# Attention score stage: a deeper ring for the off-window mask and fewer waits in the VectorE mask step

A Trainium2 kernel in raw Bass, reviewed for correctness before it was run.

## The reference

~~~python
import numpy as np
import jax
import jax.numpy as jnp
def _softmax(x, axis=-1):
    return jax.nn.softmax(x, axis=axis)
def _gelu(x):
    return jax.nn.gelu(x, approximate=True)
def _silu(x):
    return jax.nn.silu(x)
def _sigmoid(x):
    return jax.nn.sigmoid(x)
def _layernorm(x, axis=-1, eps=1e-05):
    m = jnp.mean(x, axis=axis, keepdims=True)
    v = jnp.var(x, axis=axis, keepdims=True)
    return (x - m) / jnp.sqrt(v + eps)
def _scatter_add(tgt, idx, src, axis=0):
    return tgt.at[idx].add(src)
def _segment_sum(src, seg, n):
    return jax.ops.segment_sum(src, seg, n)
kernel_name = 'mk_gnn_resnorm_d4_gnn_r32_473abb'
def setup_inputs(seed: int=0):
    np.random.seed(seed)
    _w = jnp.asarray
    def _rec_inputs():
        import jax
        import jax.numpy as jnp
        _gk = jax.random.key(seed)
        x = -0.0006008 + 1.001 * jax.random.normal(jax.random.fold_in(_gk, 1), (3125, 256), jnp.float32)
        src = jax.random.randint(jax.random.fold_in(_gk, 2), (50000,), 0, 3125, jnp.int32)
        dst = jax.random.randint(jax.random.fold_in(_gk, 3), (50000,), 0, 3125, jnp.int32)
        _o = jnp.argsort(dst, stable=True)
        src = src[_o]
        dst = dst[_o]
        edge_type_20 = jax.random.randint(jax.random.fold_in(_gk, 13), (50000,), 0, 20, jnp.int32)
        edge_type_8 = jax.random.randint(jax.random.fold_in(_gk, 14), (50000,), 0, 8, jnp.int32)
        edge_weight1 = jax.random.uniform(jax.random.fold_in(_gk, 15), (50000, 1), jnp.float32, 0.0, 0.999998)
        node_type_4 = jax.random.randint(jax.random.fold_in(_gk, 16), (3125,), 0, 4, jnp.int32)
        return (x, src, dst, edge_type_20, edge_type_8, edge_weight1, node_type_4)
    x, src, dst, edge_type_20, edge_type_8, edge_weight1, node_type_4 = _rec_inputs()
    def _L0_gnn_setup():
        import jax, jax.numpy as jnp
        import numpy as np
        N_NODES = 10000
        N_EDGES = 10000
        NUM_RELS = 20
        IN_FEAT = 256
        OUT_FEAT = 256
        key = jax.random.key(seed)
        k1, k2, k3, k4, k5, k6 = jax.random.split(key, 6)
        h = jax.random.normal(k1, (N_NODES, IN_FEAT), dtype=jnp.float32)
        gain = float(np.sqrt(2.0))
        limit = gain * float(np.sqrt(6.0 / (IN_FEAT + OUT_FEAT)))
        weight = jax.random.uniform(k2, (NUM_RELS, IN_FEAT, OUT_FEAT), dtype=jnp.float32, minval=-limit, maxval=limit)
        norm = jax.random.uniform(k3, (N_EDGES, 1), dtype=jnp.float32)
        edge_src = jax.random.randint(k4, (N_EDGES,), 0, N_NODES, dtype=jnp.int32)
        edge_dst = jax.random.randint(k5, (N_EDGES,), 0, N_NODES, dtype=jnp.int32)
        rel_type = jax.random.randint(k6, (N_EDGES,), 0, NUM_RELS, dtype=jnp.int32)
        return {'h': h, 'weight': weight, 'norm': norm, 'edge_src': edge_src, 'edge_dst': edge_dst, 'rel_type': rel_type}
    _L0_gnn_all = _L0_gnn_setup()
    _L0_gnn_in = {k: v for k, v in _L0_gnn_all.items() if k in ('weight',)}
    del _L0_gnn_all
    def _L1_gnn_setup():
        import jax, jax.numpy as jnp
        import numpy as np
        N_NODES = 10000
        N_EDGES = 10000
        D = 256
        key = jax.random.key(seed)
        k_x, k_w, k_m, k_s, k_d = jax.random.split(key, 5)
        x = jax.random.normal(k_x, (N_NODES, D), dtype=jnp.float32)
        W = jax.random.normal(k_w, (D, D), dtype=jnp.float32)
        M = jax.random.normal(k_m, (D, D), dtype=jnp.float32)
        edge_src = jax.random.randint(k_s, (N_EDGES,), 0, N_NODES, dtype=jnp.int64)
        edge_dst = jax.random.randint(k_d, (N_EDGES,), 0, N_NODES, dtype=jnp.int64)
        return {'x': x, 'W': W, 'M': M, 'edge_src': edge_src, 'edge_dst': edge_dst}
    _L1_gnn_all = _L1_gnn_setup()
    _L1_gnn_in = {k: v for k, v in _L1_gnn_all.items() if k in ('W', 'M')}
    del _L1_gnn_all
    def _L2_gnn_setup():
        import jax, jax.numpy as jnp
        import numpy as np
        N_NODES = 625
        N_EDGES = 10000
        IN_DIM = 256
        OUT_DIM = 256
        N_HEADS = 4
        D_K = OUT_DIM // N_HEADS
        N_NTYPES = 4
        N_RELS = 8
        SQRT_DK = float(np.sqrt(D_K))
        def _typed_matmul(x, W, node_type):
            all_t = jnp.einsum('ni,tio->tno', x, W)
            return all_t[node_type, jnp.arange(x.shape[0])]
        key = jax.random.key(seed)
        ks = jax.random.split(key, 12)
        xav = lambda k, shape, fan: jax.random.normal(k, shape, jnp.float32) * (1.0 / np.sqrt(fan))
        return {'h': jax.random.normal(ks[0], (N_NODES, IN_DIM), jnp.float32), 'k_linears': xav(ks[1], (N_NTYPES, IN_DIM, OUT_DIM), IN_DIM), 'q_linears': xav(ks[2], (N_NTYPES, IN_DIM, OUT_DIM), IN_DIM), 'v_linears': xav(ks[3], (N_NTYPES, IN_DIM, OUT_DIM), IN_DIM), 'a_linears': xav(ks[4], (N_NTYPES, OUT_DIM, OUT_DIM), OUT_DIM), 'relation_att': xav(ks[5], (N_RELS, N_HEADS, D_K, D_K), D_K), 'relation_msg': xav(ks[6], (N_RELS, N_HEADS, D_K, D_K), D_K), 'relation_pri': jnp.ones((N_RELS, N_HEADS), jnp.float32), 'skip': jnp.ones((N_NTYPES,), jnp.float32), 'node_type': jax.random.randint(ks[7], (N_NODES,), 0, N_NTYPES), 'etype': jnp.sort(jax.random.randint(ks[8], (N_EDGES,), 0, N_RELS)), 'row_idx': jax.random.randint(ks[9], (N_EDGES,), 0, N_NODES), 'col_idx': jax.random.randint(ks[10], (N_EDGES,), 0, N_NODES)}
    _L2_gnn_all = _L2_gnn_setup()
    _L2_gnn_in = {k: v for k, v in _L2_gnn_all.items() if k in ('k_linears', 'q_linears', 'v_linears', 'a_linears', 'relation_att', 'relation_msg', 'relation_pri', 'skip')}
    del _L2_gnn_all
    def _L3_gnn_setup():
        import jax, jax.numpy as jnp
        import numpy as np
        N_NODES = 3125
        N_EDGES = 50000
        HIDDEN = 256
        N_LAYERS = 2
        key = jax.random.key(seed)
        k = jax.random.split(key, 7)
        x = jax.random.normal(k[0], (N_NODES, HIDDEN), dtype=jnp.float32)
        edge_index = jax.random.randint(k[1], (2, N_EDGES), 0, N_NODES, dtype=jnp.int64)
        s = 1.0 / np.sqrt(HIDDEN)
        W = jax.random.uniform(k[2], (N_LAYERS, HIDDEN, HIDDEN), jnp.float32, -s, s)
        b = jax.random.uniform(k[3], (N_LAYERS, HIDDEN), jnp.float32, -s, s)
        resW = jax.random.uniform(k[4], (HIDDEN, HIDDEN), jnp.float32, -s, s)
        resb = jax.random.uniform(k[5], (HIDDEN,), jnp.float32, -s, s)
        return {'x': x, 'edge_index': edge_index, 'W': W, 'b': b, 'resW': resW, 'resb': resb}
    _L3_gnn_all = _L3_gnn_setup()
    _L3_gnn_in = {k: v for k, v in _L3_gnn_all.items() if k in ('W', 'b', 'resW', 'resb')}
    del _L3_gnn_all
    return {'x': x, 'src': src, 'dst': dst, 'edge_type_20': edge_type_20, 'edge_type_8': edge_type_8, 'edge_weight1': edge_weight1, 'node_type_4': node_type_4, 'L0_gnn_weight': _L0_gnn_in['weight'], 'L1_gnn_W': _L1_gnn_in['W'], 'L1_gnn_M': _L1_gnn_in['M'], 'L2_gnn_k_linears': _L2_gnn_in['k_linears'], 'L2_gnn_q_linears': _L2_gnn_in['q_linears'], 'L2_gnn_v_linears': _L2_gnn_in['v_linears'], 'L2_gnn_a_linears': _L2_gnn_in['a_linears'], 'L2_gnn_relation_att': _L2_gnn_in['relation_att'], 'L2_gnn_relation_msg': _L2_gnn_in['relation_msg'], 'L2_gnn_relation_pri': _L2_gnn_in['relation_pri'], 'L2_gnn_skip': _L2_gnn_in['skip'], 'L3_gnn_W': _L3_gnn_in['W'], 'L3_gnn_b': _L3_gnn_in['b'], 'L3_gnn_resW': _L3_gnn_in['resW'], 'L3_gnn_resb': _L3_gnn_in['resb']}
def reference(x, src, dst, edge_type_20, edge_type_8, edge_weight1, node_type_4, L0_gnn_weight, L1_gnn_W, L1_gnn_M, L2_gnn_k_linears, L2_gnn_q_linears, L2_gnn_v_linears, L2_gnn_a_linears, L2_gnn_relation_att, L2_gnn_relation_msg, L2_gnn_relation_pri, L2_gnn_skip, L3_gnn_W, L3_gnn_b, L3_gnn_resW, L3_gnn_resb):
    import jax
    import jax.numpy as jnp
    def _L0_gnn_ref(h, weight, norm, edge_src, edge_dst, rel_type):
        import jax, jax.numpy as jnp
        import numpy as np
        N_NODES = 10000
        N_EDGES = 10000
        NUM_RELS = 20
        IN_FEAT = 256
        OUT_FEAT = 256
        h_all = jnp.einsum('ni,rio->nro', h, weight)
        msg = h_all[edge_src, rel_type] * norm
        agg = jax.ops.segment_sum(msg, edge_dst, num_segments=h.shape[0])
        return jax.nn.relu(agg)
    def _L1_gnn_ref(x, W, M, edge_src, edge_dst):
        import jax, jax.numpy as jnp
        import numpy as np
        N_NODES = 10000
        N_EDGES = 10000
        D = 256
        self_term = x @ W
        msg = x @ M
        agg = jax.ops.segment_sum(msg[edge_src], edge_dst, num_segments=x.shape[0])
        return jax.nn.relu(self_term + agg)
    def _L2_gnn_ref(h, k_linears, q_linears, v_linears, a_linears, relation_att, relation_msg, relation_pri, skip, node_type, etype, row_idx, col_idx):
        import jax, jax.numpy as jnp
        import numpy as np
        N_NODES = 625
        N_EDGES = 10000
        IN_DIM = 256
        OUT_DIM = 256
        N_HEADS = 4
        D_K = OUT_DIM // N_HEADS
        N_NTYPES = 4
        N_RELS = 8
        SQRT_DK = float(np.sqrt(D_K))
        def _typed_matmul(x, W, node_type):
            all_t = jnp.einsum('ni,tio->tno', x, W)
            return all_t[node_type, jnp.arange(x.shape[0])]
        n = h.shape[0]
        k = _typed_matmul(h, k_linears, node_type).reshape(n, N_HEADS, D_K)
        q = _typed_matmul(h, q_linears, node_type).reshape(n, N_HEADS, D_K)
        v = _typed_matmul(h, v_linears, node_type).reshape(n, N_HEADS, D_K)
        q_att = jnp.einsum('nhd,rhde->rnhe', q, relation_att)
        v_msg = jnp.einsum('nhd,rhde->rnhe', v, relation_msg)
        aw_q_edge = q_att[etype, col_idx]
        msg_edge = v_msg[etype, row_idx]
        attn_score = jnp.sum(aw_q_edge * k[row_idx], axis=-1)
        score = attn_score * (relation_pri[etype] / SQRT_DK)
        m = jax.ops.segment_max(score, col_idx, num_segments=n)
        ex = jnp.exp(score - m[col_idx])
        denom = jax.ops.segment_sum(ex, col_idx, num_segments=n)
        alpha = ex / denom[col_idx]
        agg = jax.ops.segment_sum(alpha[..., None] * msg_edge, col_idx, num_segments=n)
        agg = agg.reshape(n, OUT_DIM)
        out = _typed_matmul(agg, a_linears, node_type)
        out = jax.nn.sigmoid(skip)[node_type][:, None] * out
        return out
    def _L3_gnn_ref(x, edge_index, W, b, resW, resb):
        import jax, jax.numpy as jnp
        import numpy as np
        N_NODES = 3125
        N_EDGES = 50000
        HIDDEN = 256
        N_LAYERS = 2
        N = x.shape[0]
        loop = jnp.arange(N, dtype=edge_index.dtype)
        src = jnp.concatenate([edge_index[0], loop])
        dst = jnp.concatenate([edge_index[1], loop])
        ew = jnp.ones(src.shape[0], dtype=x.dtype)
        deg = jax.ops.segment_sum(ew, dst, num_segments=N)
        dis = jnp.where(deg > 0, jax.lax.rsqrt(jnp.where(deg > 0, deg, 1.0)), 0.0)
        norm = dis[src] * ew * dis[dst]
        for l in range(W.shape[0]):
            x_res = x
            h = x @ W[l]
            msg = norm[:, None] * h[src]
            agg = jax.ops.segment_sum(msg, dst, num_segments=N) + b[l]
            x = jax.nn.relu(agg + x_res @ resW + resb)
        return x
    edge_index = jnp.stack([src, dst])
    x = _layernorm(x + _L0_gnn_ref(x, L0_gnn_weight, edge_weight1, src, dst, edge_type_20), axis=-1)
    x = _layernorm(x + _L1_gnn_ref(x, L1_gnn_W, L1_gnn_M, src, dst), axis=-1)
    x = _layernorm(x + _L2_gnn_ref(x, L2_gnn_k_linears, L2_gnn_q_linears, L2_gnn_v_linears, L2_gnn_a_linears, L2_gnn_relation_att, L2_gnn_relation_msg, L2_gnn_relation_pri, L2_gnn_skip, node_type_4, edge_type_8, src, dst), axis=-1)
    x = _layernorm(x + _L3_gnn_ref(x, edge_index, L3_gnn_W, L3_gnn_b, L3_gnn_resW, L3_gnn_resb), axis=-1)
    return x
_drawn_inputs = setup_inputs
def setup_inputs(seed=0):
    import zlib
    import numpy as np
    out = dict(_drawn_inputs(seed))
    spreads = {'L2_gnn_relation_pri': (1.0, 0.2), 'L2_gnn_skip': (1.0, 0.6)}
    factors = {}
    for name, (base, spread) in spreads.items():
        noise = np.random.default_rng([zlib.crc32(name.encode()), seed]).standard_normal(out[name].shape)
        drawn = base * np.exp(spread * noise) if base else spread * noise
        out[name] = jnp.asarray(drawn.astype(out[name].dtype))
    for name, factor in factors.items():
        out[name] = (out[name] * factor).astype(out[name].dtype)
    return out
~~~

## The kernel before

This version passed the check below.

Parts that the change does not touch are left out, as marked.

~~~python
from contextlib import ExitStack
import concourse.bass as bass
from concourse import mybir
F32 = mybir.dt.float32
I32 = mybir.dt.int32
BF16 = mybir.dt.bfloat16
ALU = mybir.AluOpType
ACT = mybir.ActivationFunctionType
AX = mybir.AxisListType
P = 128
NODES = 3125
EDGES = 50000
D = 256
HEADS = 4
DK = D // HEADS
RELS20 = 20
RELS8 = 8
NTYPES = 4
SQRT_DK = 8.0
EPS = 1e-5
NT = -(-NODES // P)
LAST = NODES - (NT - 1) * P
ROWS = NT * P
EP = 125
EJ = EDGES // EP
SLOTS = 16
GROUP = 2
TILES = (EDGES + NT * (GROUP * P - 1)) // (GROUP * P) * GROUP
CHUNK = 4
CHUNKS = SLOTS // CHUNK
GROUPS = CHUNK // GROUP
assert TILES % (2 * CHUNK) == 0
ACCW = D + HEADS
REC = 8
F_ROW20, F_SRC, F_ROW8, F_DST, F_WEIGHT = range(5)
NO_DST = 255.0
BIG = 3.0e38
# ... lines 38 to 42 left out
def sems(ctx, nc, stage, *names):
    return [ctx.enter_context(nc.semaphore(f"{stage}_{n}")) for n in names]
# ... lines 45 to 65 left out
def sort_and_relation_table(nc, m, a):
    with ExitStack() as ctx:
        def sb(name, shape, dt=F32):
            return ctx.enter_context(nc.sbuf_tensor(name, shape, dt))
# ... lines 70 to 101 left out
        HG = GROUPS20 // 2
        BEFORE_TOTALS = 4
        table = m.table20.rearrange("(n r) d -> n (r d)", r=RELS20)
        SG = 8
        NG = EJ // SG
# ... lines 107 to 143 left out
        def _(act):
            def load(t):
                nc.scalar.activation(xs[:, 0, :], window(m.x, t), ACT.Copy).then_inc(xs_ready, 1)
            def node_tile(t, first, last):
                act.wait_ge(turned, t + 1)
                if not first:
                    act.wait_ge(product, t * GROUPS20)
                nc.scalar.activation(xt[:, 0, :, :], bank(m, 6, 0, D).rearrange("p (k n) -> p k n", k=2),
                                     ACT.Copy).then_inc(xt_ready, 1)
                if not last:
                    load(t + 1)
                for g in range(GROUPS20):
                    if not first and g % HG == 0:
                        act.wait_ge(stored[g // HG], t * 16)
                    act.wait_ge(product, t * GROUPS20 + g + 1)
# ... lines 159 to 167 left out
        def _(pe):
            def node_tile(t, first):
# ... lines 170 to 174 left out
                for g in range(GROUPS20):
                    if g >= 6:
                        pe.wait_ge(emptied, t * GROUPS20 + g - 5)
                    elif not first and g == 0:
                        pe.wait_ge(emptied, t * GROUPS20)
                    for k in (0, 1):
# ... lines 181 to 193 left out
        def _(dve):
# ... lines 195 to 232 left out
            step(nc.vector.tensor_tensor_scan(small[:, 3, 1:NT + 1], small[:, 2, 0:NT], small[:, 2, 0:NT], 0.0, ALU.add, ALU.max))
            step(nc.vector.scalar_tensor_tensor(sm(4), sm(3), float(P), bank(m, 7, 0, NT)[0:EP, :], ALU.mult, ALU.add))
            step(nc.vector.tensor_tensor(sm(5), sm(4), sm(1), ALU.subtract))
            step(nc.vector.tensor_scalar(sm(6), sm(5), -1.0, None, ALU.add))
            step(nc.vector.tensor_tensor(count[:, :, :], count[:, :, :],
                                         small[0:EP, 6, 0:NT].rearrange("p (b o) -> p b o", o=1).to_broadcast([EP, NT, EJ]), ALU.add))
            step(nc.vector.tensor_tensor(count[:, :, :], count[:, :, :], onehot[:, :, :], ALU.mult))
            step(nc.vector.tensor_reduce(pos[:, :], count[:, :, :].rearrange("p b j -> p j b"), AX.X, ALU.add))
            step(nc.vector.tensor_copy(fld_i(fld, 0), pos[:, :]))
            step(nc.vector.tensor_single_scalar(fld_i(fld, 2), fld_i(fld, 0), 7, op=ALU.logical_shift_right))
            step(nc.vector.tensor_single_scalar(fld_i(fld, 3), fld_i(fld, 0), P - 1, op=ALU.bitwise_and))
            step(nc.vector.tensor_copy(fld[:, 0, :], fld_i(fld, 3)))
            step(nc.vector.tensor_copy(pos[:, :], fld_i(fld, 2)))
            step(nc.vector.scalar_tensor_tensor(pos[:, :], fld[:, 0, :], float(TILES), pos[:, :], ALU.mult, ALU.add))
            done = steps[0]
            def stage(g, b, first):
                if not first:
                    dve.wait_ge(scattered[b], (g - b) * (SG * 8))
                    dve.wait_ge(chain, done)
                nc.vector.tensor_copy(slots[:, b, :], pos[:, bass.ds(g * SG, SG)]).then_inc(staged, 1)
                nc.vector.tensor_copy(rows[:, b, :, :], rec[:, bass.ds(g * SG, SG), :]).then_inc(staged, 1)
            stage(0, 0, True)
            stage(1, 1, True)
            with dve.Fori(1, NG // 2, 1) as pair:
                for b in (0, 1):
                    stage(pair * 2 + b, b, False)
            step(nc.vector.memset(tiles_f[:, :], -1.0))
            for b in range(NT):
                step(nc.vector.tensor_scalar(cmp[:, :], m.tile_ids[0:1, :], small[0:1, 3, b:b + 1], None, ALU.is_ge))
                step(nc.vector.tensor_tensor(tiles_f[:, :], tiles_f[:, :], cmp[:, :], ALU.add))
            step(nc.vector.tensor_copy(m.win[0:1, :], tiles_f[:, :]))
    with ExitStack() as ctx:
        back, = sems(ctx, nc, "sorted", "records_back")
        block = ctx.enter_context(nc.Block())
        @block.sync
        def _(sp):
            for s in m.spent:
                sp.sem_clear(s)
            sp.dma_start(m.rec[:, :, :], m.records.rearrange("(p t) f -> p t f", p=P)).then_inc(back, 16)
            sp.wait_ge(back, 16)
def fld_i(fld, k):
    return fld[:, k, :].bitcast(I32)
def edge_buffers(ctx, nc, m, stage):
    m.g = ctx.enter_context(nc.sbuf_tensor(f"{stage}_g", [P, SLOTS, ACCW], F32))
    m.onehot = ctx.enter_context(nc.sbuf_tensor(f"{stage}_onehot", [P, SLOTS, P], F32))
    m.dst_bc = ctx.enter_context(nc.sbuf_tensor(f"{stage}_dst_bc", [P, 2, CHUNK * P], F32))
    m.gather_stages += 1
def slot_gathered(eng, m, s, c, j):
    k = c * CHUNK + j
    before = 16 * -(-(TILES - k) // SLOTS) * (m.gather_stages - 1)
    eng.wait_ge(m.gathered[k], (s - c) * (16 // CHUNKS) + (before + 16))
def stage_records(act, nc, m, t, c, field, used, ready):
    act.wait_ge(used, t + CHUNK)
    act.wait_ge(used, 1)
    nc.scalar.activation(m.rows_i[:, c, :], m.rec[:, bass.ds(t, CHUNK), field], ACT.Copy)
    nc.scalar.activation(m.chunk[:, c, :, :], m.rec[:, bass.ds(t, CHUNK), :], ACT.Copy).then_inc(ready, 1)
def gather_all(pool, m, table, staged):
    def step(s, c, live):
        if live(0):
            pool.wait_ge(staged, s + 1)
            pool.sem_inc(m.tick, 1)
            for j in range(CHUNK):
                pool.indirect_dma_start(
                    out=m.g[:, c * CHUNK + j, 0:D], out_offset=None, in_=table,
                    in_offset=bass.IndirectOffsetOnAxis(ap=m.rows_i[:, c, j:j + 1], axis=0)
                ).then_inc(m.gathered[c * CHUNK + j], 16)
    over_chunks(pool, step, 0)
def windows_of(eng, m, t):
    return [eng.value_load(m.win[0:1, bass.ds(t + g * GROUP, 1)], min_val=0, max_val=NT - 1) for g in range(GROUPS)]
def over_chunks(eng, step, lag):
    total = TILES // CHUNK
    turns = total // CHUNKS
    exists = lambda s: lambda d: 0 <= s - d < total
    assert lag <= CHUNKS
    for s in range(CHUNKS):
        step(s, s, exists(s))
    with eng.Fori(1, turns, 1) as turn:
        for c in range(CHUNKS):
            step(turn * CHUNKS + c, c, lambda d: True)
    for s in range(turns * CHUNKS, total + lag):
        step(s, s % CHUNKS, exists(s))
def aggregate_edges(nc, m, stage, table, field, weighted=False, count=False):
    width = D + 1 if count else D
    BANKS = 8
    with ExitStack() as ctx:
        edge_buffers(ctx, nc, m, stage)
        multiplied, onehot_ready, added, staged = sems(
            ctx, nc, stage, "multiplied", "onehot_ready", "added", "staged")
        block = ctx.enter_context(nc.Block())
        @block.gpsimd
        def _(pool):
            gather_all(pool, m, table, staged)
        @block.scalar
        def _(act):
            over_chunks(act, lambda s, c, live: live(0) and stage_records(
                act, nc, m, s * CHUNK, c, field, multiplied, staged), 0)
        @block.tensor
        def _(pe):
            pe.sem_inc(multiplied, SLOTS)
            def step(s, c, live):
                if live(0):
                    pe.wait_ge(onehot_ready, s + 1)
                    for j in range(CHUNK):
                        k = c * CHUNK + j
                        if j % GROUP == 0:
                            pe.wait_ge(added, s * GROUPS + j // GROUP + 1)
                        slot_gathered(pe, m, s, c, j)
                        pe.matmul(bank(m, k // GROUP % BANKS, 0, width), m.onehot[:, k, :], m.g[:, k, 0:width],
                                  start=(j % GROUP == 0), stop=(j % GROUP == GROUP - 1)).then_inc(multiplied, 1)
            over_chunks(pe, step, 0)
        @block.vector
        def _(dve):
            if count:
                nc.vector.memset(m.g[:, :, D:D + 1], 1.0).then_inc(added, BANKS)
            else:
                dve.sem_inc(added, BANKS)
            def onehots(s, c):
                dve.wait_ge(staged, s + 1)
                for j in range(CHUNK):
                    rec = m.chunk[:, c, j, :]
                    out = m.onehot[:, c * CHUNK + j, :]
                    if weighted:
                        ins = nc.vector.tensor_scalar(out, m.cols[:, :], rec[:, F_DST:F_DST + 1],
                                                      rec[:, F_WEIGHT:F_WEIGHT + 1], ALU.is_equal, ALU.mult)
                    else:
                        ins = nc.vector.tensor_scalar(out, m.cols[:, :], rec[:, F_DST:F_DST + 1], None, ALU.is_equal)
                ins.then_inc(onehot_ready, 1)
            def add(s, c):
                wins = windows_of(dve, m, s * CHUNK)
                for g in range(GROUPS):
                    dve.wait_ge(multiplied, s * CHUNK + (g + 1) * GROUP + SLOTS)
                    dve.wait_ge(added, s * GROUPS + g + BANKS)
                    acc = window(m.acc, wins[g], 0, width)
                    nc.vector.tensor_tensor(acc, acc, bank(m, (c * GROUPS + g) % BANKS, 0, width), ALU.add).then_inc(added, 1)
            def step(s, c, live):
                if live(0):
                    onehots(s, c)
                if live(1):
                    add(s - 1, (c - 1) % CHUNKS)
            over_chunks(dve, step, 1)
def destination_rows(nc, m):
    with ExitStack() as ctx:
        turned, copied, stored = sems(ctx, nc, "rows", "turned", "copied", "stored")
        flat = ctx.enter_context(nc.sbuf_tensor("flat_rows", [P, 4, P], F32))
        block = ctx.enter_context(nc.Block())
        parts = [(b, min(P, TILES - b * P)) for b in range(-(-TILES // P))]
        @block.tensor
        def _(pe):
            for b, n in parts:
                mm = pe.transpose(m.ps[0:n, 0, b * P:(b + 1) * P], m.rec[:, b * P:b * P + n, F_DST], m.ident[:, :])
            mm.then_inc(turned, 1)
        @block.vector
        def _(dve):
            dve.wait_ge(turned, 1)
            for b, n in parts:
                ins = nc.vector.tensor_copy(flat[0:n, b, :], m.ps[0:n, 0, b * P:(b + 1) * P])
            ins.then_inc(copied, 1)
        @block.sync
        def _(sp):
            sp.wait_ge(copied, 1)
            for b, n in parts:
                sp.dma_start(m.dst_rows[b * P * P:(b * P + n) * P].rearrange("(t e) -> t e", e=P),
                             flat[0:n, b, :]).then_inc(stored, 16)
            sp.wait_ge(stored, 16 * len(parts))
def spread_rows(sp, m, used, loaded):
    with sp.Fori(0, TILES // (2 * CHUNK), 1) as pair:
        for b in (0, 1):
            sp.wait_ge(used, pair * 2 + b + 1)
            sp.dma_start(m.dst_bc[:, b, :],
                         m.dst_rows[bass.ds((pair * 2 + b) * (CHUNK * P), CHUNK * P)]
                         .rearrange("(o n) -> o n", o=1).to_broadcast([P, CHUNK * P])).then_inc(loaded[b], 16)
def attention_scores(nc, m):
    with ExitStack() as ctx:
        def sb(name, shape, dt=F32):
            return ctx.enter_context(nc.sbuf_tensor(name, shape, dt))
        R = 2 * CHUNK
        onehot_t = sb("onehot_t", [P, 2, CHUNK * P])
        off = sb("off", [P, R, P])
        masked = sb("masked", [P, CHUNK, HEADS, P])
        prod = sb("prod", [P, 2, CHUNK, D])
        sc = sb("sc", [P, 2, CHUNK * HEADS])
        tmax = sb("tmax", [P, CHUNK, HEADS])
        edge_buffers(ctx, nc, m, "score")
        (staged, spread_ready, q_spread, scored, saved, multiplied, masked_ready, masked_turned, reduced, maxed,
         zeroed) = sems(
            ctx, nc, "score", "staged", "spread_ready", "q_spread", "scored", "saved", "multiplied",
            "masked_ready", "masked_turned", "reduced", "maxed", "zeroed")
        loaded = sems(ctx, nc, "score", "loaded0", "loaded1")
        block = ctx.enter_context(nc.Block())
        @block.sync
        def _(sp):
            spread_rows(sp, m, spread_ready, loaded)
        @block.gpsimd
        def _(pool):
            gather_all(pool, m, m.table8k, staged)
        @block.tensor
        def _(pe):
            def step(s, c, live):
                if live(0):
                    wins = windows_of(pe, m, s * CHUNK)
                    pe.wait_ge(spread_ready, s + 3)
                    for j in range(CHUNK):
                        if j % GROUP == 0:
                            pe.wait_ge(multiplied, s * CHUNK + j + GROUP)
                        pe.matmul(bank(m, j, 0, D), onehot_t[:, c % 2, j * P:(j + 1) * P], window(m.q, wins[j // GROUP]),
                                  start=True, stop=True).then_inc(q_spread, 1)
                if live(1):
                    for g in range(GROUPS):
                        pe.wait_ge(masked_ready, (s - 1) * GROUPS + g + 1)
                        pe.wait_ge(reduced, (s - 1) * GROUPS + g + 1)
                        for j in range(g * GROUP, (g + 1) * GROUP):
                            for h in range(HEADS):
                                mm = pe.transpose(bank(m, 4 + j, h * P, (h + 1) * P), masked[:, j, h, :], m.ident[:, :])
                        mm.then_inc(masked_turned, 1)
            over_chunks(pe, step, 1)
        @block.scalar
        def _(act):
            def step(s, c, live):
                if live(0):
                    stage_records(act, nc, m, s * CHUNK, c, F_ROW8, scored, staged)
                if live(2):
                    b, t = c % 2, (s - 2) * CHUNK
                    act.wait_ge(scored, t + CHUNK + SLOTS)
                    for j in range(CHUNK):
                        if j % GROUP == 0:
                            act.wait_ge(masked_turned, (s - 2) * GROUPS + j // GROUP + 1)
                        for h in range(HEADS):
                            ins = nc.scalar.activation(masked[:, j, h, :], off[:, b * CHUNK + j, :], ACT.Identity,
                                                       bias=sc[:, b, j * HEADS + h:j * HEADS + h + 1], scale=1.0)
                        if j % GROUP == GROUP - 1:
                            ins.then_inc(masked_ready, 1)
            act.wait_ge(zeroed, 1)
            over_chunks(act, step, 2)
        @block.vector
        def _(dve):
            dve.sem_inc(scored, SLOTS)
            dve.sem_inc(spread_ready, 2)
            dve.sem_inc(multiplied, CHUNK)
            dve.sem_inc(masked_turned, GROUPS)
            dve.sem_inc(reduced, GROUPS)
            nc.vector.memset(m.mx[:, :, :], -BIG).then_inc(zeroed, 1)
            def masks(s, c):
                b = c % 2
                if not (isinstance(s, int) and s < 2):
                    dve.wait_ge(q_spread, (s - 1) * CHUNK)
                dve.wait_ge(loaded[b], (s - b) * 8 + 16)
                nc.vector.tensor_scalar(onehot_t[:, b, :], m.dst_bc[:, b, :], m.rowid[:, :], None,
                                        ALU.is_equal).then_inc(spread_ready, 1)
                dve.wait_ge(staged, s + 1)
                if not (isinstance(s, int) and s < 2):
                    dve.wait_ge(masked_ready, (s - 1) * GROUPS)
                for j in range(CHUNK):
                    nc.vector.tensor_scalar(off[:, b * CHUNK + j, :], m.cols[:, :], m.chunk[:, c, j, F_DST:F_DST + 1],
                                            -BIG, ALU.not_equal, ALU.mult)
            def scores(s, c):
                b, t = c % 2, s * CHUNK
                for j in range(CHUNK):
                    slot_gathered(dve, m, s, c, j)
                    dve.wait_ge(q_spread, t + j + 1)
                    nc.vector.tensor_tensor(prod[:, b, j, :], m.g[:, c * CHUNK + j, 0:D], bank(m, j, 0, D),
                                            ALU.mult).then_inc(multiplied, 1)
                dve.wait_ge(multiplied, t + 2 * CHUNK)
                nc.vector.tensor_reduce(sc[:, b, :], prod[:, b, :, :].rearrange("p j (h d) -> p (j h) d", h=HEADS),
                                        AX.X, ALU.add).then_inc(scored, CHUNK)
            def keep(s, c):
                b, t = c % 2, s * CHUNK
                dve.wait_ge(scored, t + CHUNK + SLOTS)
                nc.vector.tensor_copy(m.scores[:, bass.ds(t, CHUNK), :].rearrange("p t h -> p (t h)"), sc[:, b, :])
            def maxima(s, c):
                if not (isinstance(s, int) and s == 0):
                    dve.wait_ge(maxed, s * GROUPS)
                for g in range(GROUPS):
                    dve.wait_ge(masked_turned, (s + 1) * GROUPS + g + 1)
                    both = m.ps[:, 4 + g * GROUP:4 + (g + 1) * GROUP, :].rearrange("p j (h e) -> p h j e", h=HEADS)
                    nc.vector.tensor_reduce(tmax[:, g, :], both, AX.XY, ALU.max).then_inc(reduced, 1)
                wins = windows_of(dve, m, s * CHUNK)
                for g in range(GROUPS):
                    dve.wait_ge(reduced, (s + 1) * GROUPS + g + 1)
                    if g:
                        dve.wait_ge(maxed, s * GROUPS + g)
                    mx = window(m.mx, wins[g])
                    nc.vector.tensor_tensor(mx, mx, tmax[:, g, :], ALU.max).then_inc(maxed, 1)
            def step(s, c, live):
                if live(0):
                    masks(s, c)
                if live(1):
                    scores(s - 1, (c - 1) % CHUNKS)
                if live(2):
                    maxima(s - 2, (c - 2) % CHUNKS)
                if live(1):
                    keep(s - 1, (c - 1) % CHUNKS)
            over_chunks(dve, step, 2)
def attention_sum(nc, m):
    with ExitStack() as ctx:
        def sb(name, shape, dt=F32):
            return ctx.enter_context(nc.sbuf_tensor(name, shape, dt))
        R = 2 * CHUNK
        onehot_t = sb("onehot_t2", [P, 2, CHUNK * P])
        diff = sb("diff", [P, 2, CHUNK, HEADS])
        vx = sb("vx", [P, R, ACCW])
        edge_buffers(ctx, nc, m, "sum")
        (staged, spread_ready, onehot_ready, max_spread, diff_ready, exp_ready, by_act, by_dve, multiplied,
         added) = sems(
            ctx, nc, "sum", "staged", "spread_ready", "onehot_ready", "max_spread", "diff_ready", "exp_ready",
            "by_act", "by_dve", "multiplied", "added")
        loaded = sems(ctx, nc, "sum", "loaded0", "loaded1")
        block = ctx.enter_context(nc.Block())
        DVE_HEADS, ACT_HEADS = (0, 1), (2, 3)
        @block.sync
        def _(sp):
            spread_rows(sp, m, spread_ready, loaded)
        @block.gpsimd
        def _(pool):
            gather_all(pool, m, m.table8v, staged)
        @block.tensor
        def _(pe):
            def step(s, c, live):
                if live(0):
                    wins = windows_of(pe, m, s * CHUNK)
                    pe.wait_ge(spread_ready, s + 3)
                    pe.wait_ge(diff_ready, s + 1)
                    for j in range(CHUNK):
                        mm = pe.matmul(bank(m, c % 2, j * HEADS, (j + 1) * HEADS), onehot_t[:, c % 2, j * P:(j + 1) * P],
                                       window(m.mx, wins[j // GROUP]), start=True, stop=True)
                    mm.then_inc(max_spread, 1)
                if live(2):
                    cc = (c - 2) % CHUNKS
                    pe.wait_ge(by_dve, s - 1)
                    pe.wait_ge(by_act, s - 1)
                    for j in range(CHUNK):
                        if j % GROUP == 0:
                            pe.wait_ge(added, (s - 2) * GROUPS + j // GROUP + 1)
                        pe.matmul(bank(m, 4 + (cc * CHUNK + j) // GROUP % 4, 0, ACCW), m.onehot[:, cc * CHUNK + j, :],
                                  vx[:, (cc % 2) * CHUNK + j, :], start=(j % GROUP == 0),
                                  stop=(j % GROUP == GROUP - 1)).then_inc(multiplied, 1)
            over_chunks(pe, step, 2)
        @block.scalar
        def _(act):
            def step(s, c, live):
                if live(3):
                    b, cc = (c - 3) % 2, (c - 3) % CHUNKS
                    act.wait_ge(exp_ready, s - 2)
                    for j in range(CHUNK):
                        slot_gathered(act, m, s - 3, cc, j)
                        for h in ACT_HEADS:
                            ins = nc.scalar.activation(vx[:, b * CHUNK + j, h * DK:(h + 1) * DK],
                                                       m.g[:, cc * CHUNK + j, h * DK:(h + 1) * DK], ACT.Copy,
                                                       scale=vx[:, b * CHUNK + j, D + h:D + h + 1])
                    ins.then_inc(by_act, 1)
                if live(2):
                    b = c % 2
                    act.wait_ge(multiplied, (s - 2) * CHUNK + CHUNK + SLOTS - R)
                    act.wait_ge(diff_ready, s + 1)
                    nc.scalar.activation(vx[:, b * CHUNK:(b + 1) * CHUNK, D:ACCW], diff[:, b, :, :], ACT.Exp).then_inc(exp_ready, 1)
                if live(0):
                    stage_records(act, nc, m, s * CHUNK, c, F_ROW8, multiplied, staged)
            act.wait_ge(added, 1)
            over_chunks(act, step, 3)
        @block.vector
        def _(dve):
            dve.sem_inc(multiplied, SLOTS)
            dve.sem_inc(spread_ready, 2)
            dve.sem_inc(diff_ready, 2)
            dve.sem_inc(added, 4)
            def onehots(s, c):
                b = c % 2
                if not (isinstance(s, int) and s < 2):
                    dve.wait_ge(max_spread, s - 1)
                dve.wait_ge(loaded[b], (s - b) * 8 + 16)
                nc.vector.tensor_scalar(onehot_t[:, b, :], m.dst_bc[:, b, :], m.rowid[:, :], None,
                                        ALU.is_equal).then_inc(spread_ready, 1)
                dve.wait_ge(staged, s + 1)
                for j in range(CHUNK):
                    nc.vector.tensor_scalar(m.onehot[:, c * CHUNK + j, :], m.cols[:, :], m.chunk[:, c, j, F_DST:F_DST + 1],
                                            None, ALU.is_equal).then_inc(onehot_ready, 1)
            def differences(s, c):
                b = c % 2
                if not (isinstance(s, int) and s < 2):
                    dve.wait_ge(exp_ready, s - 1)
                dve.wait_ge(max_spread, s + 1)
                nc.vector.tensor_tensor(diff[:, b, :, :].rearrange("p j h -> p (j h)"),
                                        m.scores[:, bass.ds(s * CHUNK, CHUNK), :].rearrange("p t h -> p (t h)"),
                                        bank(m, b, 0, CHUNK * HEADS), ALU.subtract).then_inc(diff_ready, 1)
            def weigh(s, c):
                b, t = c % 2, s * CHUNK
                dve.wait_ge(exp_ready, s + 1)
                for j in range(CHUNK):
                    slot_gathered(dve, m, s, c, j)
                    for h in DVE_HEADS:
                        ins = nc.vector.tensor_scalar(vx[:, b * CHUNK + j, h * DK:(h + 1) * DK],
                                                      m.g[:, c * CHUNK + j, h * DK:(h + 1) * DK],
                                                      vx[:, b * CHUNK + j, D + h:D + h + 1], None, ALU.mult)
                ins.then_inc(by_dve, 1)
            def add(s, c, wins):
                for g in range(GROUPS):
                    dve.wait_ge(multiplied, s * CHUNK + (g + 1) * GROUP + SLOTS)
                    dve.wait_ge(added, s * GROUPS + g + 4)
                    acc = window(m.acc, wins[g])
                    nc.vector.tensor_tensor(acc, acc, bank(m, 4 + (c * GROUPS + g) % 4, 0, ACCW), ALU.add).then_inc(added, 1)
            def step(s, c, live):
                if live(0):
                    onehots(s, c)
                wins = windows_of(dve, m, (s - 3) * CHUNK) if live(3) else None
                if live(1):
                    differences(s - 1, (c - 1) % CHUNKS)
                if live(2):
                    weigh(s - 2, (c - 2) % CHUNKS)
                if live(3):
                    add(s - 3, (c - 3) % CHUNKS, wins)
            over_chunks(dve, step, 3)
def layer_norm(nc, m, stage, prepare, out):
    with ExitStack() as ctx:
        chain, stats_ready, root_ready = sems(ctx, nc, stage, "norm_chain", "norm_stats", "norm_root")
        block = ctx.enter_context(nc.Block())
        @block.vector
        def _(dve):
            steps = [0]
            def step(ins):
                steps[0] += 1
                ins.then_inc(chain, 1)
                dve.wait_ge(chain, steps[0])
            prepare(step)
            for t in range(NT):
                step_or_none = nc.vector.bn_stats(m.stats[:, t, :], m.acc[:, t, 0:D])
            step(step_or_none)
            for t in range(NT):
# ... lines 659 to 669 left out
def dense_pair(nc, m, stage, src, w_left, w_right, table, left_scale, left_keep, right_keep, right_bias):
    with ExitStack() as ctx:
        def sb(name, shape, dt=F32):
            return ctx.enter_context(nc.sbuf_tensor(f"{stage}_{name}", shape, dt))
# ... lines 674 to 681 left out
        KEEPS = 1 + (left_keep is not None)
# ... lines 683 to 701 left out
        def _(pe):
            def tile(t, b, first):
                if not first:
                    pe.wait_ge(xt_ready, t - 1)
                pe.wait_ge(xs_ready, t + 1)
# ... lines 707 to 722 left out
        def _(act):
            def load(t, b, first):
                if not first:
                    act.wait_ge(turned, t - 1)
                    act.wait_ge(turned, 1)
                nc.scalar.activation(xs[:, b, :], window(src, t, 0, D), ACT.Copy).then_inc(xs_ready, 1)
            def tile(t, b, first):
                if not first:
                    act.wait_ge(stored[b], (t - b) * 8)
                    if left_keep is not None:
                        act.wait_ge(kept, 2 * (t - 1))
                act.wait_ge(product, t + 1)
# ... lines 735 to 753 left out
        def _(dve):
            def tile(t, b, first):
                if not first:
                    dve.wait_ge(product, t - 1)
                dve.wait_ge(turned, t + 1)
# ... lines 759 to 763 left out
                else:
                    nc.vector.tensor_tensor(window(right_keep, t, 0, D), right_bias, right, ALU.add).then_inc(kept, 1)
                if left_keep is not None:
                    dve.wait_ge(tb_ready, t + 1)
                    nc.vector.tensor_copy(window(left_keep, t, 0, D), tb[:, b, :]).then_inc(kept, 1)
            over_tiles(dve, tile)
def attention_tables(nc, m, a):
    with ExitStack() as ctx:
        def sb(name, shape, dt=F32):
            return ctx.enter_context(nc.sbuf_tensor(name, shape, dt))
# ... lines 774 to 811 left out
        def _(pe):
# ... lines 813 to 817 left out
            def tile(t, first, last):
# ... lines 819 to 830 left out
                mm.then_inc(typed, 1)
                if not last:
                    turn(t + 1)
                pe.wait_ge(kv_ready, t + 1)
# ... lines 835 to 840 left out
                for g in range(8):
                    j, h = g // HEADS, g % HEADS
                    s, n = (odd, t * 4 + g // 2 - 1) if g % 2 else (even, t * 4 + g // 2 - 1)
                    if g >= 4 or not first:
                        pe.wait_ge(s, n)
                    o = (h % 2) * DK
# ... lines 847 to 858 left out
        def to_table(eng, copy, t, first, half, done):
            for g in range(half, 8, 2):
                j, h = g // HEADS, g % HEADS
                if not first:
                    eng.wait_ge(stored[j], t * 16)
                eng.wait_ge(product, t * 8 + g + 1)
                copy(tb[:, j, :, h * DK:(h + 1) * DK], bank(m, 4 + g % 4, 0, 512).rearrange("p (r e) -> p r e", r=RELS8)).then_inc(done, 1)
        @block.scalar
        def _(act):
            copy = lambda o, i: nc.scalar.activation(o, i, ACT.Copy)
            copy(xs[:, :], m.x[:, 0, :]).then_inc(xs_ready, 1)
            def tile(t, first, last):
                if not last:
                    act.wait_ge(turned, t + 1)
                    act.wait_ge(turned, 1)
# ... lines 874 to 884 left out
        def _(dve):
# ... lines 886 to 910 left out
            def tile(t, first, last):
                dve.wait_ge(typed, t + 1)
                nc.vector.tensor_copy(window(m.q, t), bank(m, 2, 0, D)).then_inc(q_kept, 1)
                if not last:
                    typed_columns(t + 1)
                to_table(dve, nc.vector.tensor_copy, t, first, 0, even)
# ... lines 917 to 921 left out
def attention_output(nc, m, a):
    with ExitStack() as ctx:
        def sb(name, shape, dt=F32):
            return ctx.enter_context(nc.sbuf_tensor(name, shape, dt))
# ... lines 926 to 948 left out
        def _(pe):
# ... lines 950 to 955 left out
            def multiply(t, b, first):
                if not first:
                    pe.wait_ge(summed, t - 1)
                pe.wait_ge(xt_ready, t + 1)
# ... lines 960 to 991 left out
        def _(dve):
# ... lines 993 to 1010 left out
            def turned_copy(t, b, first):
                if not first:
                    dve.wait_ge(product, t - 1)
                dve.wait_ge(turned, t + 1)
# ... lines 1015 to 1049 left out
def four_graph_layers(nc, a, out):
    with ExitStack() as ctx:
        def sb(name, shape, dt=F32):
            return ctx.enter_context(nc.sbuf_tensor(name, shape, dt))
# ... lines 1054 to 1066 left out
        m.ps = ctx.enter_context(nc.psum_tensor("ps", [P, 8, 512], F32))
        m.records = nc.dram_tensor("records", (P * TILES, REC), F32, kind="Internal").ap()
        m.table20 = nc.dram_tensor("table20", (ROWS * RELS20, D), F32, kind="Internal").ap()
        m.dst_rows = nc.dram_tensor("dst_rows", (TILES * P,), F32, kind="Internal").ap()
        m.table1 = nc.dram_tensor("table1", (ROWS, D), F32, kind="Internal").ap()
        m.table8k = nc.dram_tensor("table8k", (ROWS * RELS8, D), F32, kind="Internal").ap()
        m.table8v = nc.dram_tensor("table8v", (ROWS * RELS8, D), F32, kind="Internal").ap()
# ... lines 1074 to 1076 left out
        with ExitStack() as c2:
            made, = sems(c2, nc, "ids", "made")
            m.spent.append(made)
            ids_i = c2.enter_context(nc.sbuf_tensor("ids_i", [1, TILES], I32))
# ... lines 1081 to 1089 left out
        m.acc = sb("acc", [P, NT, ACCW])
        m.rows_i = sb("rows_i", [P, CHUNKS, CHUNK], I32)
        m.chunk = sb("chunk", [P, CHUNKS, CHUNK, REC])
        m.stats = sb("stats", [P, NT, 6])
        m.mv = sb("mv", [P, NT, 2])
# ... lines 1095 to 1100 left out
        m.bias = sb("bias", [P, 3, D])
        m.gathered = sems(ctx, nc, "all", *(f"gathered{k}" for k in range(SLOTS)))
        m.gather_stages = 0
        m.mx_written, m.bias_in = sems(ctx, nc, "all", "mx_written", "bias_in")
# ... lines 1105 to 1169 left out
_INS = {
# ... lines 1171 to 1176 left out
def kernel(**inputs):
# ... lines 1178 to 1182 left out
    for short, name in _INS.items():
        v = np.ascontiguousarray(inputs[name])
        arrays[f"in_{short}"] = v
        a.__dict__[short] = nc.dram_tensor(f"in_{short}", v.shape, mybir.dt.from_np(v.dtype), kind="ExternalInput").ap()
    out = nc.dram_tensor("out_x", (NODES, D), F32, kind="ExternalOutput").ap()
# ... lines 1188 to 1191 left out
~~~

## The change

The score stage keeps a per-chunk mask `off` that VectorE builds and ScalarE adds to the scores before the running maximum. The change deepens the ring from two chunks to four, `off = sb("off", [P, SLOTS, P])`, and makes ScalarE index it by chunk modulo four. With four chunks of slack, VectorE should no longer need to wait on `q_spread` and `masked_ready` at the head of `masks`, because waits later in its own step already cover the reuse. The aim is to take two stalls per chunk off VectorE.

~~~diff
--- before.py
+++ after.py
@@ -404,11 +404,10 @@
 def attention_scores(nc, m):
     with ExitStack() as ctx:
         def sb(name, shape, dt=F32):
             return ctx.enter_context(nc.sbuf_tensor(name, shape, dt))
-        R = 2 * CHUNK
         onehot_t = sb("onehot_t", [P, 2, CHUNK * P])
-        off = sb("off", [P, R, P])
+        off = sb("off", [P, SLOTS, P])
         masked = sb("masked", [P, CHUNK, HEADS, P])
         prod = sb("prod", [P, 2, CHUNK, D])
         sc = sb("sc", [P, 2, CHUNK * HEADS])
         tmax = sb("tmax", [P, CHUNK, HEADS])
@@ -456,9 +455,9 @@
                     for j in range(CHUNK):
                         if j % GROUP == 0:
                             act.wait_ge(masked_turned, (s - 2) * GROUPS + j // GROUP + 1)
                         for h in range(HEADS):
-                            ins = nc.scalar.activation(masked[:, j, h, :], off[:, b * CHUNK + j, :], ACT.Identity,
+                            ins = nc.scalar.activation(masked[:, j, h, :], off[:, (c - 2) % CHUNKS * CHUNK + j, :], ACT.Identity,
                                                        bias=sc[:, b, j * HEADS + h:j * HEADS + h + 1], scale=1.0)
                         if j % GROUP == GROUP - 1:
                             ins.then_inc(masked_ready, 1)
             act.wait_ge(zeroed, 1)
@@ -472,16 +471,12 @@
             dve.sem_inc(reduced, GROUPS)
             nc.vector.memset(m.mx[:, :, :], -BIG).then_inc(zeroed, 1)
             def masks(s, c):
                 b = c % 2
-                if not (isinstance(s, int) and s < 2):
-                    dve.wait_ge(q_spread, (s - 1) * CHUNK)
                 dve.wait_ge(loaded[b], (s - b) * 8 + 16)
                 nc.vector.tensor_scalar(onehot_t[:, b, :], m.dst_bc[:, b, :], m.rowid[:, :], None,
                                         ALU.is_equal).then_inc(spread_ready, 1)
                 dve.wait_ge(staged, s + 1)
-                if not (isinstance(s, int) and s < 2):
-                    dve.wait_ge(masked_ready, (s - 1) * GROUPS)
                 for j in range(CHUNK):
                     nc.vector.tensor_scalar(off[:, b * CHUNK + j, :], m.cols[:, :], m.chunk[:, c, j, F_DST:F_DST + 1],
                                             -BIG, ALU.not_equal, ALU.mult)
             def scores(s, c):
~~~

## The check

The check is the build for the chip, then a run in the instruction-level simulator with its race detector on. The run must end, and the outputs must be finite and agree with the reference within bounds. The ways it can end:

A. it passes
B. a data race: two accesses to the same memory (SBUF, PSUM or DRAM) that nothing orders, a PSUM bank conflict among them
C. a semaphore race: a wait that different increments can meet, or an increment or clear that is not ordered with a wait and can change what the wait sees
D. deadlock or hang: instructions wait on each other for ever, whether the build finds the cycle, the simulator stops, or the run times out
E. NaN or inf turns up in an output or on the way
F. wrong values: finite, but they differ from the reference by more than the check allows
G. a read of memory that was never written or still holds another tile's data, or an access out of bounds
H. the build refuses the kernel: no space, an operand or instruction that the hardware rules do not allow, or a check of the builder such as low-precision accumulation
I. the chip stops the program with an error

## The review, before the run

**`off`, the place that deserves the least trust.** The writer is VectorE in `masks(s, c)`; the reader is ScalarE two chunks later.

- The reader now uses slots `(c - 2) % CHUNKS * CHUNK + j`. Chunks 0, 1, 2 and 3 map to slots 0–3, 4–7, 8–11 and 12–15.
- The writer still reads `off[:, b * CHUNK + j, :]` with `b = c % 2`. Chunks 0 and 2 both write slots 0–3; chunks 1 and 3 both write slots 4–7.

The buffer is four chunks deep for the reader and two for the writer. Two consequences follow.

First, reuse. `masks(2)` rewrites slots 0–3, which ScalarE reads for chunk 0 in its own step 2. The deleted `dve.wait_ge(masked_ready, (s - 1) * GROUPS)` was what ordered them; at s = 2 it asked for 2, which is chunk 0 fully masked. The waits that remain before that write are:
- `loaded[0]` ≥ 32. The sync queue issues that load after `spread_ready` ≥ 3, which is `masks(0)`. ScalarE is not involved.
- `staged` ≥ 3. ScalarE raises this in `stage_records` for s = 2, which comes before its `live(2)` block reads `off` in the same step.
- `maxima(s - 2)` waits on `masked_turned`, which would imply chunk 0 was read, but it runs after `masks(s)`. Before `masks(2)`, no maxima has run at all. In general `masks(s)` follows only `maxima(s - 3)`, while the slot's last reader is chunk s − 2.

Nothing orders the write after the read. The two also overlap in time. Both start from `scores(0)` raising `scored`. ScalarE then runs sixteen activations with a pointer bias over slots 0–3. VectorE needs only one copy and one 512-wide compare before it writes slot 0. The Trainium skill's "Trainium Architecture — The Big Picture" says engines run in parallel and synchronise only through semaphores.

Second, slots 8–15 are never written by this stage. ScalarE reads them first for chunk 2, in its step 4. That is an unwritten read, but it comes two steps after the unordered pair.

**`onehot_t`, removed `q_spread` wait.** `masks(s)` overwrites the half that TensorE read for chunk s − 2. `scores(s - 2)` ran in VectorE's step s − 1 and waited up to `q_spread` ≥ (s − 2)·4 + 4 = (s − 1)·4, the removed value. That wait was redundant; safe.

**`sc`.** `scores(s)` rewrites the half that ScalarE used as bias for chunk s − 2. In step s, `maxima(s - 2)` waits for `masked_turned`, which TensorE raises after `masked_ready` for that chunk. `scores(s)` runs in step s + 1; safe without the removed wait.

**`masked`.** ScalarE still waits on `masked_turned`, preloaded with GROUPS, before rewriting each pair; safe.

**`m.chunk` and `m.rows_i`.** Reuse is four chunks apart behind `scored`, preloaded with 16. VectorE reads the chunk in `masks` before raising `scored`; safe.

**PSUM.** Query rows use banks 0–3 behind `multiplied`; turned masks use banks 4–7 behind `reduced`. Neither is changed.

**Counts.** TILES = 440, so there are 110 chunks: 27 turns of four, then the tail. The change removes waits only and leaves all increments. No wait gains a new target, so no new deadlock appears.

**Space.** `off` grows from 4 KiB to 8 KiB per partition. This stage's own buffers come to about 57 KiB, so refusal looks unlikely, though some persistent allocations are not shown.

**Indexing.** `%` and `*` bind left to right, giving ((c − 2) mod 4)·4 + j, at most 15; in bounds. Moving the writer to `c * CHUNK + j` would make the removed `masked_ready` wait redundant, since `maxima(s - 4)` precedes `masks(s)` by two steps. The writer was not moved.

**Which comes first.** The unordered write is reached in step 2, before the unwritten slots are read in step 4 and long before any output is compared.

Chances: A 1%, B 86%, C 1%, D 1%, E 3%, F 2%, G 5%, H 1%, I 0%.

Forecast: B

## The result

The version failed with a data race.

~~~text
RaceCondition: Single-core race (core 0)
READ(off) without proper synchronization with prior op WRITE(off) which is DVE instruction #2079, but this READ is only synchronized with DVE instructions through #2076.
Prior Instruction I-4898 : DVE TensorScalarPtr wait:S[score_staged]>=3 out=[dt.float32@off_set:[[2048, 128], [1, 128]]] in=[dt.float32@cols_set:[[128, 128], [1, 128]], dt.float32@chunk_set+67:[[128, 128], [1, 1]], -300000000000000000000000000000000000000] op0=AluOpType.not_equal reverse0=False op1=AluOpType.mult reverse1=False apply_transpose=False is_tensor_scalar_addr=False is_scalar_tensor_tensor=False is_tensor_tensor_scan=False negate_second_output=False 
Current Instruction I-4522 : ACT Activation wait:S[score_masked_turned]>=1 out=[dt.float32@masked_set:[[2048, 128], [1, 128]]] in=[dt.float32@off_set:[[2048, 128], [1, 128]], dt.float32@sc_set:[[32, 128], [1, 1]], 1, 0] func=ActivationFunctionType.Identity 
~~~

## The repair

A later version passed the same check. Against the failing version:

~~~diff
--- before.py
+++ after.py
@@ -471,19 +471,19 @@
             dve.sem_inc(reduced, GROUPS)
             nc.vector.memset(m.mx[:, :, :], -BIG).then_inc(zeroed, 1)
             def masks(s, c):
                 b = c % 2
                 dve.wait_ge(loaded[b], (s - b) * 8 + 16)
                 nc.vector.tensor_scalar(onehot_t[:, b, :], m.dst_bc[:, b, :], m.rowid[:, :], None,
                                         ALU.is_equal).then_inc(spread_ready, 1)
                 dve.wait_ge(staged, s + 1)
                 for j in range(CHUNK):
-                    nc.vector.tensor_scalar(off[:, b * CHUNK + j, :], m.cols[:, :], m.chunk[:, c, j, F_DST:F_DST + 1],
+                    nc.vector.tensor_scalar(off[:, c * CHUNK + j, :], m.cols[:, :], m.chunk[:, c, j, F_DST:F_DST + 1],
                                             -BIG, ALU.not_equal, ALU.mult)
             def scores(s, c):
                 b, t = c % 2, s * CHUNK
                 for j in range(CHUNK):
                     slot_gathered(dve, m, s, c, j)
                     dve.wait_ge(q_spread, t + j + 1)
                     nc.vector.tensor_tensor(prod[:, b, j, :], m.g[:, c * CHUNK + j, 0:D], bank(m, j, 0, D),
                                             ALU.mult).then_inc(multiplied, 1)
                 dve.wait_ge(multiplied, t + 2 * CHUNK)
~~~

## Why

**The fault.** `off` has one writer, VectorE in `masks`, and one reader, ScalarE two chunks later. The change moved the reader to a ring of four chunks, `off[:, (c - 2) % CHUNKS * CHUNK + j, :]`. The writer stayed on a ring of two, `off[:, b * CHUNK + j, :]` with `b = c % 2`. The change also deleted `dve.wait_ge(masked_ready, (s - 1) * GROUPS)`, which had protected the two-chunk ring. Chunks 0 and 2 are therefore both written to slots 0–3, and nothing holds the second write until ScalarE has read the first.

**The message, decoded.**
- The write waits on `score_staged` ≥ 3, which is `staged, s + 1` at s = 2. Its column operand is `chunk_set+67`. With 32 words per chunk and 8 per record, 67 = 2·32 + 0·8 + 3, so it is chunk 2, j = 0, field `F_DST`. Its output has no offset, so it is slot 0.
- The read waits on `score_masked_turned` ≥ 1, which is `(s - 2) * GROUPS + j // GROUP + 1` at s = 2, j = 0. It also reads `off` at offset 0. It is ScalarE's mask of chunk 0.
- The read is synchronised through DVE #2076 and the write is #2079. In step 1 VectorE ends with the `tensor_reduce` of `scores(0)` and the copy in `keep(0)`. Step 2 starts with the `onehot_t` compare and then the first `off` write. These are four consecutive compute instructions. The wait of the last one rides on the instruction, as the dump shows. So #2076 fits the reduce, whose `then_inc(scored, CHUNK)` releases ScalarE, and #2079 is the write three later.

ScalarE's `scored` wait covers `masks(0)`, the write it needs. It says nothing of `masks(2)`. In the other direction, the waits left inside `masks(2)` ahead of its `off` writes are `loaded[0]` and `staged`. ScalarE raises `staged` before its `live(2)` block reads `off`. `maxima(0)` waits on ScalarE's work indirectly, but it runs after `masks(2)` in the same step. The tool lists the write as the prior operation, so in that run chunk 2's mask was recorded in slot 0 ahead of chunk 0's read.

**The repair.** One line changes: the writer becomes `off[:, c * CHUNK + j, :]`. The last earlier read of the slots that chunk s writes is now that of chunk s − 4. `maxima(s - 4)` runs in step s − 2 and waits up to `masked_turned` ≥ (s − 2)·2. With the preload of 2, TensorE reaches that only after turning chunk s − 4, and it waits on `masked_ready` before turning. So ScalarE has finished reading the slots two steps before they are rewritten. The two rings now agree and a real chain of waits separates the pair, so this cures the race.

It also removes a second fault, not reached in the run: with the old writer, slots 8–15 were never written in this stage, yet ScalarE read them for chunks 2 and 3.

**The deleted waits.** Both deleted waits stay deleted in the version that passes. The `q_spread` wait was redundant, because `scores(s - 2)` already waits up to `q_spread` ≥ (s − 1)·4. The `masked_ready` wait was needed only while the writer cycled over two chunks. Putting it back alone would order this pair but leave slots 8–15 unwritten (not run).

**Not settled.** No run shows what the failing version would have computed, or how the unwritten slots would have been reported.

## On a chip

The hazard stands on a chip too, by the code and the skill's "Trainium Architecture — The Big Picture", which has the engines run in parallel with only semaphores between them: ScalarE could add chunk 2's mask to chunk 0's scores, depending on timing. Whatever the timing, it would also read slots 8–15, which this stage never writes, and so build running maxima from old SBUF contents. No chip run is shown, and whether the final output would leave the check's bounds is not settled.

## The review in hindsight

The review named the fault, the pair and the letter. The deciding step was to put the writer's index beside the reader's: "The buffer is four chunks deep for the reader and two for the writer." It then went through the waits remaining before `masks(2)` and saw that `maxima` runs too late in the step to help.

Its timing estimate, "VectorE needs only one copy and one 512-wide compare before it writes slot 0", matches the distance from #2076 to #2079. It worded the hazard as a write not ordered after a read, whereas the tool flagged the read, with the write as the prior operation; it is the same unordered pair.

Its judgement that the `q_spread` wait was redundant, and that `c * CHUNK + j` on the writer would make the `masked_ready` wait redundant, agrees with the repair that passed.

## What to carry to other kernels

When a ring is made deeper, find every index into it, writers and readers, and work out the slot for one full turn on each side; a larger allocation does not deepen the ring for a side that still uses the old modulus. When a wait is deleted because the new depth makes it unnecessary, find the remaining wait that now covers the reuse, and check that its target implies the last read has finished and that it stands before the overwrite in program order. Also check that every slot read is a slot somebody writes.
